# A change to a kernel

A Trainium2 kernel in raw Bass. Each change is traced through the code before it is run; then its result is given, and at the end why.

## The inputs

From the reference program:

~~~python
kernel_name = 'mk_adaln_d2_jaxref_r8_1b7aad'
~~~

The reference program's inputs, by name, type and shape:

~~~text
L0_attn_x: float32 [2, 1024, 128]
L0_attn_Wq: float32 [128, 128]
L0_attn_Wk: float32 [128, 128]
L0_attn_Wv: float32 [128, 128]
L0_ffn_cn_w1: float32 [128, 128]
L0_ffn_cn_b1: float32 [128]
L0_ffn_cn_w2: float32 [128, 64]
L0_ffn_cn_b2: float32 [64]
L0_ffn_cn_w3: float32 [64, 32]
L0_ffn_cn_b3: float32 [32]
L0_ffn_cn_w4: float32 [32, 1]
L0_ffn_cn_b4: float32 [1]
L0_ffn_gc_w1: float32 [128, 64]
L0_ffn_gc_b1: float32 [64]
L0_ffn_gc_w2: float32 [64, 32]
L0_ffn_gc_b2: float32 [32]
L0_ffn_gc_w3: float32 [32, 1]
L0_ffn_gc_b3: float32 [1]
L0_ffn_adaptive_range: float32 [1]
L0_c: float32 [2, 128]
L0_wmod: float32 [128, 768]
L1_attn_norm_w: float32 [2, 128]
L1_attn_in_proj_w: float32 [2, 512, 128]
L1_attn_conv_w: float32 [2, 256, 4]
L1_attn_conv_b: float32 [2, 256]
L1_attn_x_proj_w: float32 [2, 40, 256]
L1_attn_dt_w: float32 [2, 256, 8]
L1_attn_dt_b: float32 [2, 256]
L1_attn_A_log: float32 [2, 256, 16]
L1_attn_Dp: float32 [2, 256]
L1_attn_out_w: float32 [2, 128, 256]
L1_ffn_ln_gamma: float32 [128]
L1_ffn_ln_beta: float32 [128]
L1_ffn_router_w: float32 [128, 8]
L1_ffn_gate_up_w: float32 [8, 128, 1024]
L1_ffn_down_w: float32 [8, 512, 128]
L1_ffn_shared_gate_up_w: float32 [128, 256]
L1_ffn_shared_down_w: float32 [128, 128]
L1_c: float32 [2, 128]
L1_wmod: float32 [128, 768]
~~~

## The kernel

This version passes the check below. Parts that the changes do not touch are left out, as marked.

~~~python
from contextlib import ExitStack
import numpy as np
import concourse.bass as bass
from concourse import mybir
# ... lines 5 to 10 stand in the diff
P = 128
NB = 2
S = 1024
D = 128
TOK = NB * S
NT = TOK // P
TB = S // P
CH = 512
NC = TOK // CH
H, HD = 16, 8
BH = NB * H
DI, DS, DTR, KW = 256, 16, 8, 4
NBLK = DI // P
# ... lines 24 to 29 stand in the diff
NCK = 1 + (S - P) // STEP
assert P + (NCK - 1) * STEP == S
EPS = 1e-5
BETA = 0.6
CPL_COLS = ("cn_b1", "cn_b2", "cn_b3", "cn_w4", "cn_b4", "gc_b1", "gc_b2", "gc_w3", "gc_b3", "adaptive_range")
class Sig:
    def __init__(self, nc, ctx, name):
        self.sem = ctx.enter_context(nc.semaphore(name))
        self.n = 0
    def up(self, by=1):
        self.n += by
        return self.sem, by
    def at(self):
        return self.sem, self.n
class Ring:
    def __init__(self, nc, ctx):
        self.full = [ctx.enter_context(nc.semaphore(f"bank_full{k}")) for k in range(8)]
        self.free = [ctx.enter_context(nc.semaphore(f"bank_free{k}")) for k in range(8)]
        self.used = [0] * 8
        self.tiles, self.first, self.turn = [], 0, 0
    def bind(self, tiles, first=0):
        self.tiles, self.first, self.turn = tiles, first, 0
    def take(self):
        i = self.turn % len(self.tiles)
        self.turn += 1
        k = self.first + i
        use = self.used[k]
        self.used[k] += 1
        return Bank(self.tiles[i], (self.free[k], use), (self.full[k], use + 1), (self.free[k], use + 1))
class Bank:
    def __init__(self, ps, open_, full, left):
        self.ps, self.open, self.full, self.left = ps, open_, full, left
def wait_from(engine, sem, n):
    if n > 0:
        engine.wait_ge(sem, n)
def build(nc, A, out):
    ctx = ExitStack()
    with ctx:
        K = Kernel(nc, ctx, A, out)
# ... lines 69 to 74 left out
class Kernel:
    def __init__(self, nc, ctx, A, out):
        self.nc, self.ctx, self.A, self.out = nc, ctx, A, out
        self.pe, self.ve, self.ac, self.po, self.sp = nc.tensor, nc.vector, nc.scalar, nc.gpsimd, nc.sync
        self.ring = Ring(nc, ctx)
    def sb(self, scope, name, shape, dt=F32):
        return scope.enter_context(self.nc.sbuf_tensor(name, shape, dt))
    def banks(self, scope, name, n, first=0, wide=1):
        shape = [P, CH] if wide == 1 else [P, wide, CH]
        return [scope.enter_context(self.nc.psum_tensor(f"{name}{k}", shape, F32)) for k in range(n)]
    def sig(self, name):
        return Sig(self.nc, self.ctx, name)
# ... lines 87 to 93 left out
    def constants(self):
        A, ctx, pe, ve, ac, po, sp = self.A, self.ctx, self.pe, self.ve, self.ac, self.po, self.sp
        sb = lambda n, s, d=F32: self.sb(ctx, n, s, d)
        self.X = sb("x", [P, NT, D])
        self.HT = sb("h_t", [P, TOK])
        self.N = sb("normed", [P, NT, D])
        self.ident = sb("ident", [P, P])
        self.identb = sb("identb", [P, P], BF16)
        self.half = sb("minus_half", [P, NT])
# ... lines 103 to 111 left out
        self.mrow = [sb(f"mod_row{l}", [P, NB, 6, D]) for l in range(2)]
# ... lines 113 to 115 left out
        self.in_k = self.sig("in_ident")
        self.in_w = self.sig("in_weights")
# ... lines 118 to 121 left out
        self.ln_stats, self.ln_aggr, self.ln_eps, self.ln_root, self.normed = (
            self.sig(n) for n in ("ln_stats", "ln_aggr", "ln_eps", "ln_root", "normed"))
        self.mod_v, self.mod_g = self.sig("mod_vector"), self.sig("mod_gpsimd")
        for l in range(2):
            ac.dma_start(self.cT[l][:], A[f"cT{l}"]).then_inc(*self.in_c[l].up(16))
            ac.dma_start(self.wmod[l][:], A[f"L{l}_wmod"]).then_inc(*self.in_c[l].up(16))
        for b in range(NB):
            sp.dma_start(self.X[:, b * TB:(b + 1) * TB, :],
                         A["L0_attn_x"][b].rearrange("(k p) d -> p k d", p=P)).then_inc(*self.in_x[b].up(16))
        sp.dma_start(self.ident[:], A["k_ident"]).then_inc(*self.in_k.up(16))
        po.memset(self.half[:], -0.5).then_inc(*self.const_set.up())
        self.half_set = self.const_set.at()
        ac.wait_ge(*self.in_k.at())
        ac.activation(self.identb[:], self.ident[:], ACT.Copy).then_inc(*self.identb_set.up())
    def ac_silu_c(self, l):
        self.ac.wait_ge(*self.in_c[l].at())
        self.ac.activation(self.sil[l][:], self.cT[l][:], ACT.Silu).then_inc(*self.silu_c.up())
    def pe_mod_cols(self, l):
        pe, bank = self.pe, self.ring.take()
# ... lines 141 to 149 left out
        ve, m, step = self.ve, self.mcol[l], self.col_step
# ... lines 151 to 171 left out
        pe, ve, ac = self.pe, self.ve, self.ac
# ... lines 173 to 193 left out
    def po_finish_rows(self, l, rows_in):
        po, step, n = self.po, self.gate_rows, NB * D
        row = lambda i: self.mrow[l][:, :, i, :]
# ... lines 197 to 204 left out
        po = self.po
# ... lines 206 to 211 left out
    def layer_norm(self, src, ready):
        ve = self.ve
        def ve_stats(b):
            for m in ready[b]:
                ve.wait_ge(*m)
            tiles = range(b * TB, (b + 1) * TB)
# ... lines 218 to 234 left out
    def turn(self, normed, scale, bias, extra=(), to=None):
        pe, ve, ac = self.pe, self.ve, self.ac
        def pe_turn(c, bank):
            wait_from(pe, *bank.open)
            for j in range(4):
                pe.wait_ge(*normed[4 * c + j])
                mm = pe.transpose(bank.ps[:, j * P:(j + 1) * P], self.N[:, 4 * c + j, :], self.ident[:])
            mm.then_inc(bank.full[0], 1)
        def ac_turn(c, bank, dst):
            for m in extra:
                ac.wait_ge(*m)
            ac.wait_ge(*bank.full)
            ac.activation(dst, bank.ps[:], ACT.Identity, scale=scale(c // 2),
                          bias=bias(c // 2) if bias else 0.0).then_inc(bank.left[0], 1)
        def ve_turn(c, bank, dst):
            for m in extra:
                ve.wait_ge(*m)
            ve.wait_ge(*bank.full)
            if bias:
                ve.tensor_scalar(dst, bank.ps[:], scale(c // 2), bias(c // 2), ALU.mult, ALU.add).then_inc(
                    bank.left[0], 1)
            else:
                ve.tensor_scalar(dst, bank.ps[:], scale(c // 2), None, ALU.mult).then_inc(bank.left[0], 1)
        done = []
        pe.wait_ge(*self.in_k.at())
        for c in range(NC):
            bank = self.ring.take()
            pe_turn(c, bank)
            (ac_turn, ve_turn)[c % 2](c, bank, to(c) if to else self.HT[:, c * CH:(c + 1) * CH])
            done.append(bank.left)
        return done
    PARTS = ((0, TB), (TB, 3 * TB // 2), (3 * TB // 2, NT))
    def add_gated(self, src, l, i, ready):
        ve, po = self.ve, self.po
        def gated(engine, step, lo, hi, marks):
            b, n = lo // TB, hi - lo
            for m in marks:
                engine.wait_ge(*m)
            row = self.mrow[l][:, b, i:i + 1, :].to_broadcast([P, n, D])
            engine.tensor_tensor(src[:, lo:hi, :], src[:, lo:hi, :], row, ALU.mult).then_inc(*step.up())
            engine.wait_ge(*step.at())
            engine.tensor_tensor(self.X[:, lo:hi, :], self.X[:, lo:hi, :], src[:, lo:hi, :], ALU.add).then_inc(
                *step.up())
            return step.at()
        done = []
        for k, (lo, hi) in enumerate(self.PARTS):
            done.append(gated(po, self.mod_g, lo, hi, ready[k]) if k == 2 else gated(ve, self.mod_v, lo, hi, ready[k]))
        return done
    def mod_rows(self, dst, src, l, shift, normed):
        ve, po = self.ve, self.po
        def shifted(engine, step, lo, hi):
            b, n = lo // TB, hi - lo
            row = lambda i: self.mrow[l][:, b, i:i + 1, :].to_broadcast([P, n, D])
# ... lines 288 to 294 left out
        for k, (lo, hi) in enumerate(self.PARTS):
            done.append(shifted(po, self.mod_g, lo, hi) if k == 2 else shifted(ve, self.mod_v, lo, hi))
        return done
    def attention(self):
        nc, A, pe, ve, ac, po, sp = self.nc, self.A, self.pe, self.ve, self.ac, self.po, self.sp
        with ExitStack() as scope:
# ... lines 301 to 343 left out
            SC = float(HD) ** -0.5
# ... lines 345 to 615 left out
        A, pe, ve, ac, sp = self.A, self.pe, self.ve, self.ac, self.sp
# ... lines 617 to 797 left out
    def mamba(self):
        nc, A, pe, ve, ac, po, sp = self.nc, self.A, self.pe, self.ve, self.ac, self.po, self.sp
        with ExitStack() as scope:
# ... lines 801 to 885 left out
            for l in range(NL):
                with ExitStack() as pre:
                    self.ring.bind(self.banks(pre, f"m{l}_ps", 4))
                    wide = [pre.enter_context(nc.psum_tensor(f"m{l}_wide{k}", [P, S], F32)) for k in range(2)]
# ... lines 890 to 900 left out
        ve, step = self.ve, self.tri_set
# ... lines 902 to 912 left out
        ve, ac = self.ve, self.ac
        N, ssq = self.N, self.stat[:, :, 0]
# ... lines 915 to 931 left out
    def mamba_inputs(self, l, wide, xm_ready, rms, in_w):
        pe, ve, ac, po, sp = self.pe, self.ve, self.ac, self.po, self.sp
        N, hp, xb, zs, delta, du, dr = self.N, self.hp, self.xb, self.zs, self.delta, self.du, self.dr
        iw, xw, cw, cb, dtw, nw, ring = self.iw, self.xw, self.cw, self.cb, self.dtw, self.nw, self.ring
# ... lines 936 to 942 left out
        normed = []
# ... lines 944 to 950 left out
        ht = self.turn(normed, lambda b: nw[:, l:l + 1], None, (in_w,),
                       to=lambda c: hp[:, chunk[c][0], KW - 1 + chunk[c][1]:KW - 1 + chunk[c][1] + CH])
# ... lines 953 to 958 left out
        conv, low, mids, read_low, dx = {}, {}, {}, {}, {}
# ... lines 960 to 1106 left out
        def pe_du_turn(b, c, n, bank):
# ... lines 1108 to 1110 left out
            for i in range(n):
                for blk in range(NBLK):
                    lo, to = (c + i) * STEP, i * DI + blk * P
# ... lines 1114 to 1169 left out
        def turn_time(b):
            bank = ring.take()
            pe_b_turn(b, bank)
            ready = [ve_b_turn(b, bank)]
# ... lines 1174 to 1178 left out
            banks = []
# ... lines 1180 to 1183 left out
        for c in range(NC):
# ... lines 1185 to 1187 left out
            summed = ve_taps(c, bank)
# ... lines 1189 to 1207 left out
        for engine in (pe, ac, po, ve, sp):
            for m in last:
                engine.wait_ge(*m)
    def mamba_out(self, l, last_y):
        pe, ve, ring = self.pe, self.ve, self.ring
        zs, ow = self.zs, self.ow
        def pe_out(c, bank):
# ... lines 1215 to 1217 left out
            for j in range(4):
                t = 4 * c + j
                b, off = t // TB, (t % TB) * P
# ... lines 1221 to 1236 left out
    def mamba_scan(self, l):
        nc, pe, ve, ac, po, sp = self.nc, self.pe, self.ve, self.ac, self.po, self.sp
        with ExitStack() as scope:
            vps = [scope.enter_context(nc.psum_tensor(f"v{l}_{k}", [P, S], F32)) for k in range(NBLK)]
            hps = scope.enter_context(nc.psum_tensor(f"h{l}", [P, S], F32))
            yps = scope.enter_context(nc.psum_tensor(f"y{l}", [P, S], F32))
# ... lines 1243 to 1252 left out
            def sp_c_row(b, n):
# ... lines 1254 to 1256 left out
                sp.dma_start(csb[g % 3][:], self.c_dram[l, b, n:n + 1, :].to_broadcast([P, S])).then_inc(
                    *c_in[g % 3].up(16))
            def ac_filter(b, n):
                g = state(b, n)
                wait_from(ac, vmm.sem, NBLK * (g - 2))
                for c in range(NCK):
                    lo = c * STEP + DS if c else 0
                    w = ac.activation(wf[g % 3][:, lo:c * STEP + P], tri[min(c, 1)][:], ACT.Copy,
                                      scale=self.bT[b][:, c, n:n + 1])
                w.then_inc(*wset.up())
            def ac_decay(b, n):
                for blk in range(NBLK):
                    u = NBLK * state(b, n) + blk
                    wait_from(ac, hs.sem, u - 3)
                    ac.activation(da[u % 4], delta[:, blk, b, :], ACT.Exp,
                                  scale=am[:, l, blk, n:n + 1]).then_inc(*decay.up())
# ... lines 1273 to 1278 left out
            def po_skip(b):
                wait_from(po, gated.sem, NBLK * (NB * l + b))
                po.tensor_scalar(yacc, xb[:, 1, b, :], self.dp[:, l, 1:2], None, ALU.mult).then_inc(*skip.up())
# ... lines 1282 to 1290 left out
            def ve_scan(b, n, blk):
# ... lines 1292 to 1296 left out
                ve.tensor_tensor_scan((hps[:], hh)[blk], da[u % 4], vps[blk][:], 0.0, ALU.mult, ALU.add).then_inc(*hs.up())
            def ve_output(b, n):
# ... lines 1299 to 1302 left out
                ve.tensor_tensor(yp[0], hps[:], csb[g % 3][:], ALU.mult).then_inc(*ys.up())
            def po_output(b, n):
# ... lines 1305 to 1308 left out
                po.tensor_tensor(yp[1], hh, csb[g % 3][:], ALU.mult).then_inc(*yg.up())
# ... lines 1310 to 1313 left out
                po.tensor_tensor(yacc, yacc, yp[1], ALU.add).then_inc(*added.up())
            def pe_sum(b, n):
                pe.wait_ge(ys.sem, state(b, n) + 1)
                for c in range(2):
                    mm = pe.matmul(yps[:, c * CH:(c + 1) * CH], self.ident[:], yp[0][:, c * CH:(c + 1) * CH],
                                   start=False, stop=(n == DS - 1), skip_group_check=True)
                mm.then_inc(*ysum.up())
            def ve_gate(b, blk):
                ve.wait_ge((ysum, added)[blk].sem, state(b, DS - 1) + 1)
                y = (yps[:], yacc)[blk]
                ve.tensor_tensor(zs[:, blk, b, :], zs[:, blk, b, :], y, ALU.mult).then_inc(*gated.up())
# ... lines 1325 to 1334 left out
            for g, (b, n) in enumerate(states):
# ... lines 1336 to 1354 left out
                if g + 1 < len(states):
                    pe_momentum(*states[g + 1], 1)
            for blk in range(NBLK):
                y_ready[NB - 1] = ve_gate(NB - 1, blk)
            return y_ready
    def experts(self):
        nc, A, pe, ve, ac, po, sp = self.nc, self.A, self.pe, self.ve, self.ac, self.po, self.sp
        with ExitStack() as scope:
            sb = lambda n, s, d=F32: self.sb(scope, n, s, d)
            in_w = self.in_w
            gam, bet = sb("ln_gamma", [P, 1]), sb("ln_beta", [P, 1])
            rw, iota = sb("router_w", [P, E]), sb("iota", [P, E])
            sgu, sdn = sb("shared_gate_up", [P, 2 * P]), sb("shared_down", [P, D])
# ... lines 1368 to 1573 stand in the diff
        for b in range(NB):
            for m in marks[b]:
                sp.wait_ge(*m)
            sp.dma_start(self.out[b].rearrange("(k p) d -> p k d", p=P),
                         self.X[:, b * TB:(b + 1) * TB, :]).then_inc(*stored.up(16))
        sp.wait_ge(*stored.at())
def _layout(inputs):
    f = {k: np.ascontiguousarray(v) for k, v in inputs.items()}
    a = {"L0_attn_x": f["L0_attn_x"]}
    for l in range(2):
        a[f"cT{l}"] = f[f"L{l}_c"].T
        a[f"L{l}_wmod"] = f[f"L{l}_wmod"]
    for n in "qkv":
# ... lines 1587 to 1603 left out
    a["out_wT"] = m["out_w"].transpose(2, 0, 1).reshape(NBLK, P, NL, D).transpose(1, 0, 2, 3)
# ... lines 1605 to 1607 left out
    a["gate_up_w"] = f["L1_ffn_gate_up_w"]
    a["down_w"] = f["L1_ffn_down_w"].reshape(E, FB, P, D).transpose(0, 2, 1, 3)
# ... lines 1610 to 1615 left out
    for to, frm, sign in ((0, 2, 1.0), (1, 3, -1.0), (2, 0, -1.0), (3, 1, 1.0)):
# ... lines 1617 to 1619 left out
    a["k_iota"] = np.tile(np.arange(E, dtype=np.float32), (P, 1))
# ... lines 1621 to 1632 left out
~~~

## The check

Each version is built for the chip and then run in the instruction-level simulator with its race detector on. The run must end, and the outputs must be finite and agree with the reference within bounds. A version can fail by a data race, a semaphore race, a deadlock, NaN or inf, wrong values, a read of memory that it has not written, or a refusal by the build. The simulator fills memory that was never written with NaN and refuses most reads of bytes that still belong to an earlier tile. The race detector takes semaphore waits and drains, with what follows from them, as order. Queue order serves between TensorE's matmuls and transposes, except in the row-tile case below; on another engine it does not order a compute instruction's write after an earlier compute instruction's read, whatever the distance. It also counts as data races, when nothing orders them, two engines on one PSUM bank and 32-partition quadrant, reads included; two matmuls from different row tiles of one tiling mode into one bank and quadrant; and two Pool instructions in which different Q7 cores both read or both write the same 16 partitions, the cores being counted from each operand's start partition. A wait on an engine's compute instruction covers its earlier compute instructions. Most reads of SBUF or PSUM bytes last written under another tensor's name are refused, padding included.

## Change 1, to the kernel above

~~~diff
--- before.py
+++ after.py
@@ -5,6 +5,7 @@
 F32 = mybir.dt.float32
 BF16 = mybir.dt.bfloat16
 U32 = mybir.dt.uint32
+I32 = mybir.dt.int32
 ALU = mybir.AluOpType
 ACT = mybir.ActivationFunctionType
 AX_X = mybir.AxisListType.X
@@ -24,6 +25,7 @@
 NL = 2
 E, FF = 8, 512
 FB = FF // P
+NTILE = (2 * TOK + E * (P - 1)) // P
 R2 = 2 * DS
 LOW = slice(3 * R2, 3 * R2 + DTR)
 STEP = P - DS
@@ -1368,206 +1370,413 @@
             for t, n in ((gam, "ln_gamma"), (bet, "ln_beta"), (rw, "router_w"), (iota, "k_iota"),
                          (sgu, "shared_gate_up_w"), (sdn, "shared_down_w")):
                 ac.dma_start(t[:], A[n]).then_inc(*in_w.up(16))
-            gu = [sb(f"gate_up{s}", [P, 2 * FF]) for s in range(2)]
-            dn = [sb(f"down{s}", [P, FB, D]) for s in range(2)]
+            gu_all = sb("gate_up_all", [P, E * 2 * FF])
+            dn_all = sb("down_all", [P, E * FF])
+            gu = [sb(f"gate_up{s}", [P, 2 * FF]) for s in range(3)]
+            dn = [sb(f"down{s}", [P, FF]) for s in range(3)]
             hm = sb("moe_in", [P, NT, D])
-            acc = sb("moe_out", [P, NT, D])
+            acc = sb("moe_shared", [P, NT, D])
             lg = sb("logits", [P, NT, E])
             top = sb("top_values", [P, NT, 8])
             idx = sb("top_index", [P, NT, 8], U32)
             idf = sb("top_index_f", [P, NT, 8])
-            comb = sb("combine", [P, E, NT])
-            e2, w1, w2 = sb("exp_second", [P, NT]), sb("weight1", [P, NT]), sb("weight2", [P, NT])
+            e2, wt = sb("exp_second", [P, NT]), sb("weights", [P, 2 * NT])
             mk = [sb(f"mask{i}", [P, NT, E]) for i in range(2)]
-            gc = [sb(f"gate{i}", [P, CH]) for i in range(2)]
-            sg = [sb(f"silu_gate{i}", [P, CH]) for i in range(2)]
-            act = [sb(f"hidden{i}", [P, FB, CH]) for i in range(2)]
-            got = [self.sig(f"expert_in{s}") for s in range(2)]
-            gu_mm, clip, gate, hid, dn_mm, summed = (
-                self.sig(n) for n in ("gate_up_mm", "clipped", "gate_silu", "hidden", "down_mm", "summed"))
-            sh_gate, top_step, exp2 = (self.sig(n) for n in ("shared_silu", "top_step", "exp_second_done"))
-            def sp_fetch(e, s):
-                wait_from(sp, dn_mm.sem, NC * (e - 1))
-                sp.dma_start(gu[s][:], A["gate_up_w"][e:e + 1].rearrange("a d f -> (a d) f")).then_inc(*got[s].up(16))
-                sp.dma_start(dn[s][:], A["down_w"][e:e + 1].rearrange("a p k d -> (a p) k d")).then_inc(*got[s].up(16))
-            sp_fetch(0, 0)
+            both, off = sb("mask_both", [P, NT, E]), sb("offset", [P, E, NT])
+            tot, inc, first = (sb(n, [P, E, NT]) for n in ("tile_count", "count_to", "not_first"))
+            more, nte, end, base = sb("more_tiles", [P, E, NT]), *(sb(n, [P, E]) for n in ("tiles", "tile_end", "tile_base"))
+            slot, sloti, pos = sb("slot", [P, 2 * NT]), sb("slot_i", [P, 2 * NT], I32), sb("slot_pos", [P, 2 * NT])
+            ones, before = sb("ones", [P, P]), sb("before", [P, P])
+            at_p, at_t = sb("at_pos", [P, P]), sb("at_tile", [P, NTILE])
+            code, trash = sb("code", [P, 2 * NT]), sb("trash_row", [P, 1])
+            A1, B1 = sb("one_hot_pos", [P, 2 * NT, P]), sb("one_hot_tile", [P, 2 * NT, 2, NTILE])
+            past, eid = sb("past", [P, NTILE, E]), sb("expert_of", [P, NTILE], I32)
+            eidf, low, high = (sb(n, [P, NTILE]) for n in ("expert_of_f", "row_low", "row_high"))
+            src, dst = sb("row_from", [P, NTILE], U32), sb("row_to", [P, NTILE], U32)
+            ws = sb("slot_weight", [P, NTILE])
+            got = A1[:].rearrange("p (i t) d -> p i t d", i=2)
+            shg, shu = hm[:].rearrange("p t d -> p (t d)"), sb("shared_up", [P, TOK])[:]
+            xg = [sb(f"tile_rows{s}", [P, D]) for s in range(3)]
+            xt = [sb(f"tile_t{s}", [P, P]) for s in range(2)]
+            gc = [sb(f"gate{s}", [P, CH]) for s in range(2)]
+            sg = [sb(f"silu_gate{s}", [P, CH]) for s in range(2)]
+            hd = [sb(f"hidden{s}", [P, CH]) for s in range(2)]
+            yo = [sb(f"tile_out{s}", [P, D]) for s in range(3)]
+            n_dram = nc.dram_tensor("moe_normed", (TOK, D), F32, kind="Internal").ap()
+            y_dram = nc.dram_tensor("moe_out_rows", (2 * TOK + P, D), F32, kind="Internal").ap()
+            (w_in, n_put, fixed, route, exp2, sh_step, weigh, x_mm, x_out, w_copy, d_copy, up_mm, clip, gate, hid, dn_mm,
+             y_out, y_in, mixed) = (self.sig(n) for n in (
+                "experts_in", "normed_put", "route_const", "route", "exp_second_done", "shared_step", "weigh", "x_mm", "x_out",
+                "gate_up_copy", "down_copy", "gate_up_mm", "clipped", "gate_silu", "hidden", "down_mm", "y_out", "y_in",
+                "mixed"))
+            x_in = [self.sig(f"x_in{s}") for s in range(3)]
+            y_put = [self.sig(f"y_put{s}") for s in range(3)]
+            for e in range(E):
+                sp.dma_start(gu_all[:, e * 2 * FF:(e + 1) * 2 * FF],
+                             A["gate_up_w"][e:e + 1].rearrange("a d f -> (a d) f")).then_inc(*w_in.up(16))
+                sp.dma_start(dn_all[:, e * FF:(e + 1) * FF].rearrange("p (k d) -> p k d", k=FB),
+                             A["down_w"][e:e + 1].rearrange("a p k d -> (a p) k d")).then_inc(*w_in.up(16))
+            def po_constants():
+                po.iota(at_p[:], [[1, P]], base=0, channel_multiplier=0, allow_small_or_imprecise_dtypes=True).then_inc(
+                    *fixed.up())
+                po.iota(at_t[:], [[P, NTILE]], base=0, channel_multiplier=0, allow_small_or_imprecise_dtypes=True).then_inc(
+                    *fixed.up())
+                po.iota(code[:], [[P, 2 * NT]], base=1, channel_multiplier=1, allow_small_or_imprecise_dtypes=True).then_inc(
+                    *fixed.up())
+                po.iota(trash[:], [[1, 1]], base=2 * TOK + 1, channel_multiplier=1,
+                        allow_small_or_imprecise_dtypes=True).then_inc(*fixed.up())
+                po.memset(ones[:], 1.0).then_inc(*fixed.up())
+                po.memset(first[:], 1.0).then_inc(*fixed.up())
+                po.wait_ge(*fixed.at())
+                po.memset(first[:, :, 0:1], 0.0).then_inc(*fixed.up())
+            def ve_constants():
+                ve.wait_ge(*fixed.at())
+                ve.wait_ge(*self.in_k.at())
+                ve.tensor_tensor_scan(before[:], ones[:], self.ident[:], 0.0, ALU.mult, ALU.add).then_inc(*route.up())
+                ve.wait_ge(*route.at())
+                ve.tensor_tensor(before[:], before[:], self.ident[:], ALU.subtract).then_inc(*route.up())
+                return route.at()
+            po_constants()
             normed = self.layer_norm(self.X, [self.x_parts[0:1], self.x_parts[1:3]])
             m = self.mod_rows(hm, self.N, 1, 3, normed)
             normed = self.layer_norm(hm, [m, m])
-            with ExitStack() as pre:
-                ring = self.ring
-                ring.bind(self.banks(pre, "moe_ps", 8))
-                ac.wait_ge(*in_w.at())
-                ht = self.turn(normed, lambda b: gam[:], lambda b: bet[:], (in_w.at(),))
-                pe.wait_ge(*in_w.at())
-                hidden, opened = [None] * NC, []
-                def pe_shared_up(c, half, bank):
+            for b in range(NB):
+                sp.wait_ge(*normed[(b + 1) * TB - 1])
+                sp.dma_start(n_dram[b * S:(b + 1) * S].rearrange("(k p) d -> p k d", p=P),
+                             self.N[:, b * TB:(b + 1) * TB, :]).then_inc(*n_put.up(16))
+            pre = scope.enter_context(ExitStack())
+            ring = self.ring
+            ring.bind(self.banks(pre, "moe_ps", 8))
+            ac.wait_ge(*in_w.at())
+            ht = self.turn(normed, lambda b: gam[:], lambda b: bet[:], (in_w.at(),))
+            pe.wait_ge(*in_w.at())
+            ruled = ve_constants()
+            def pe_logits(bank):
+                for c in range(NC):
                     pe.wait_ge(*ht[c])
-                    wait_from(pe, *bank.open)
-                    pe.matmul(bank.ps[:], sgu[:, half * P:(half + 1) * P], self.HT[:, c * CH:(c + 1) * CH],
-                              start=True, stop=True).then_inc(bank.full[0], 1)
-                def ve_shared_clip(c, bank):
-                    ve.wait_ge(*bank.full)
-                    if c > 1:
-                        ve.wait_ge(sh_gate.sem, c - 1)
-                    ve.tensor_scalar(gc[c % 2][:], bank.ps[:], -10.0, 10.0, ALU.max, ALU.min).then_inc(bank.left[0], 1)
-                def ac_shared_silu(c, bank):
-                    ac.wait_ge(*bank.left)
-                    if c > 1:
-                        ac.wait_ge(*hidden[c - 2])
-                    ac.activation(sg[c % 2][:], gc[c % 2][:], ACT.Silu).then_inc(*sh_gate.up())
-                def ve_shared_hidden(c, bank):
-                    ve.wait_ge(*bank.full)
-                    ve.wait_ge(*sh_gate.at())
-                    ve.tensor_tensor(act[0][:, c, :], sg[c % 2][:], bank.ps[:], ALU.mult).then_inc(bank.left[0], 1)
-                    hidden[c] = bank.left
-                def shared_up(c):
-                    g, u = ring.take(), ring.take()
-                    pe_shared_up(c, 0, g)
-                    pe_shared_up(c, 1, u)
-                    ve_shared_clip(c, g)
-                    ac_shared_silu(c, g)
-                    ve_shared_hidden(c, u)
-                def pe_logits(bank):
-                    for c in range(NC):
-                        pe.wait_ge(*ht[c])
-                    wait_from(pe, *bank.open)
-                    for t in range(NT):
-                        mm = pe.matmul(bank.ps[:, t * E:(t + 1) * E], self.HT[:, t * P:(t + 1) * P], rw[:],
-                                       start=True, stop=True)
-                    mm.then_inc(bank.full[0], 1)
-                def ve_logits(bank):
-                    ve.wait_ge(*bank.full)
-                    ve.tensor_copy(lg[:].rearrange("p t e -> p (t e)"), bank.ps[:, 0:NT * E]).then_inc(bank.left[0], 1)
-                def pe_shared_down(c, bank):
-                    pe.wait_ge(*hidden[c])
-                    wait_from(pe, *bank.open)
-                    for j in range(4):
-                        mm = pe.matmul(bank.ps[:, j * P:(j + 1) * P], act[0][:, c, j * P:(j + 1) * P], sdn[:],
-                                       start=True, stop=True)
-                    mm.then_inc(bank.full[0], 1)
-                def ac_shared_out(c, bank):
-                    ac.wait_ge(*bank.full)
-                    ac.activation(acc[:, 4 * c:4 * c + 4, :].rearrange("p k d -> p (k d)"), bank.ps[:],
-                                  ACT.Copy).then_inc(bank.left[0], 1)
-                    opened.append(bank.left)
-                def ve_top():
-                    for t in range(NT):
-                        ve.max(top[:, t, :], lg[:, t, :]).then_inc(*top_step.up())
-                    ve.wait_ge(*top_step.at())
-                    for t in range(NT):
-                        ve.max_index(idx[:, t, :], top[:, t, :], lg[:, t, :]).then_inc(*top_step.up())
-                    found = top_step.at()
-                    ve.tensor_tensor(e2[:], top[:, :, 1], top[:, :, 0], ALU.subtract).then_inc(*top_step.up())
-                    return found
-                def ac_second():
-                    ac.wait_ge(*top_step.at())
-                    ac.activation(e2[:], e2[:], ACT.Exp).then_inc(*exp2.up())
-                def ve_combine(found):
-                    ve.wait_ge(*found)
-                    ve.tensor_copy(idf[:].rearrange("p t e -> p (t e)"), idx[:].rearrange("p t e -> p (t e)")).then_inc(
-                        *top_step.up())
-                    ve.wait_ge(*exp2.at())
-                    ve.tensor_scalar(w2[:], e2[:], 1.0, None, ALU.add).then_inc(*top_step.up())
-                    ve.wait_ge(*top_step.at())
-                    ve.reciprocal(w1[:], w2[:]).then_inc(*top_step.up())
-                    ve.wait_ge(*top_step.at())
-                    ve.tensor_tensor(w2[:], e2[:], w1[:], ALU.mult).then_inc(*top_step.up())
-                    ve.wait_ge(*top_step.at())
-                    for i, w in ((0, w1), (1, w2)):
-                        ve.tensor_tensor(mk[i][:], idf[:, :, i:i + 1].to_broadcast([P, NT, E]),
-                                         iota[:][:, None, :].to_broadcast([P, NT, E]), ALU.is_equal).then_inc(
-                                             *top_step.up())
-                        ve.wait_ge(*top_step.at())
-                        ve.tensor_tensor(mk[i][:], mk[i][:], w[:][:, :, None].to_broadcast([P, NT, E]),
-                                         ALU.mult).then_inc(*top_step.up())
-                    ve.wait_ge(*top_step.at())
-                    ve.tensor_tensor(comb[:].rearrange("p e t -> p t e"), mk[0][:], mk[1][:], ALU.add).then_inc(
-                        *top_step.up())
-                shared_up(0)
-                shared_up(1)
-                bank = ring.take()
-                pe_logits(bank)
-                shared_up(2)
-                shared_up(3)
-                ve_logits(bank)
-                logits = bank.left
-                for c in range(NC):
+                wait_from(pe, *bank.open)
+                for t in range(NT):
+                    mm = pe.matmul(bank.ps[:, t * E:(t + 1) * E], self.HT[:, t * P:(t + 1) * P], rw[:],
+                                   start=True, stop=True)
+                mm.then_inc(bank.full[0], 1)
+            def ve_logits(bank):
+                ve.wait_ge(*bank.full)
+                ve.tensor_copy(lg[:].rearrange("p t e -> p (t e)"), bank.ps[:, 0:NT * E]).then_inc(bank.left[0], 1)
+            def ve_top(ready):
+                ve.wait_ge(*ready)
+                for t in range(NT):
+                    ve.max(top[:, t, :], lg[:, t, :]).then_inc(*route.up())
+                ve.wait_ge(*route.at())
+                for t in range(NT):
+                    ve.max_index(idx[:, t, :], top[:, t, :], lg[:, t, :]).then_inc(*route.up())
+                ve.tensor_tensor(e2[:], top[:, :, 1], top[:, :, 0], ALU.subtract).then_inc(*route.up())
+                self.second = route.at()
+                ve.wait_ge(*route.at())
+                ve.tensor_copy(idf[:].rearrange("p t e -> p (t e)"), idx[:].rearrange("p t e -> p (t e)")).then_inc(
+                    *route.up())
+                ve.wait_ge(*route.at())
+                for i in range(2):
+                    ve.tensor_tensor(mk[i][:], idf[:, :, i:i + 1].to_broadcast([P, NT, E]),
+                                     iota[:][:, None, :].to_broadcast([P, NT, E]), ALU.is_equal).then_inc(*route.up())
+                ve.wait_ge(*route.at())
+                ve.tensor_tensor(both[:], mk[0][:], mk[1][:], ALU.add).then_inc(*route.up())
+                return route.at()
+            def ac_second():
+                ac.wait_ge(*self.second)
+                ac.activation(e2[:], e2[:], ACT.Exp).then_inc(*exp2.up())
+            def ve_weights():
+                w1, w2 = wt[:, 0:NT], wt[:, NT:]
+                ve.wait_ge(*exp2.at())
+                ve.tensor_scalar(w2, e2[:], 1.0, None, ALU.add).then_inc(*weigh.up())
+                ve.wait_ge(*weigh.at())
+                ve.reciprocal(w1, w2).then_inc(*weigh.up())
+                ve.wait_ge(*weigh.at())
+                ve.tensor_tensor(w2, e2[:], w1, ALU.mult).then_inc(*weigh.up())
+            def pe_counts(masks, bank):
+                pe.wait_ge(*masks)
+                pe.wait_ge(*ruled)
+                wait_from(pe, *bank.open)
+                flat = both[:].rearrange("p t e -> p (t e)")
+                pe.matmul(bank.ps[:, 0:P], before[:], flat, start=True, stop=True)
+                pe.matmul(bank.ps[:, P:2 * P], ones[:], flat, start=True, stop=True).then_inc(bank.full[0], 1)
+            def ve_places(bank):
+                flat = lambda t: t[:].rearrange("p e t -> p (e t)")
+                ve.wait_ge(*bank.full)
+                ve.tensor_copy(tot[:].rearrange("p e t -> p t e"),
+                               bank.ps[:, P:2 * P].rearrange("p (t e) -> p t e", e=E)).then_inc(*route.up())
+                ve.wait_ge(*route.at())
+                ve.tensor_tensor_scan(flat(inc), flat(first), flat(tot), 0.0, ALU.mult, ALU.add).then_inc(*route.up())
+                ve.wait_ge(*route.at())
+                ve.tensor_tensor(more[:], inc[:, :, NT - 1:NT].to_broadcast([P, E, NT]),
+                                 at_t[:, None, 0:NT].to_broadcast([P, E, NT]), ALU.is_gt).then_inc(*route.up())
+                ve.tensor_tensor(off[:], inc[:], tot[:], ALU.subtract).then_inc(*route.up())
+                ve.wait_ge(*route.at())
+                ve.tensor_reduce(nte[:], more[:], AX_X, ALU.add).then_inc(*route.up())
+                ve.tensor_tensor(off[:], off[:], bank.ps[:, 0:P].rearrange("p (t e) -> p e t", e=E), ALU.add).then_inc(
+                    bank.left[0], 1)
+                ve.wait_ge(*route.at())
+                ve.tensor_tensor_scan(end[:], ones[:, 0:E], nte[:], 0.0, ALU.mult, ALU.add).then_inc(*route.up())
+                ve.wait_ge(*route.at())
+                ve.tensor_tensor(base[:], end[:], nte[:], ALU.subtract).then_inc(*route.up())
+                ve.wait_ge(*route.at())
+                ve.wait_ge(*bank.left)
+                ve.scalar_tensor_tensor(out=off[:], in0=base[:][:, :, None].to_broadcast([P, E, NT]), scalar=float(P),
+                                        in1=off[:], op0=ALU.mult, op1=ALU.add).then_inc(*route.up())
+                ve.wait_ge(*route.at())
+                for i in range(2):
+                    ve.tensor_tensor(mk[i][:], mk[i][:], off[:].rearrange("p e t -> p t e"), ALU.mult).then_inc(*route.up())
+                ve.wait_ge(*route.at())
+                for i in range(2):
+                    ve.tensor_reduce(slot[:, i * NT:(i + 1) * NT], mk[i][:], AX_X, ALU.add).then_inc(*route.up())
+                ve.wait_ge(*route.at())
+                ve.tensor_copy(sloti[:], slot[:]).then_inc(*route.up())
+                ve.wait_ge(*route.at())
+                ve.tensor_scalar(sloti[:], sloti[:], P - 1, None, ALU.bitwise_and).then_inc(*route.up())
+                ve.wait_ge(*route.at())
+                ve.tensor_copy(pos[:], sloti[:]).then_inc(*route.up())
+                ve.wait_ge(*route.at())
+                ve.tensor_tensor(slot[:], slot[:], pos[:], ALU.subtract).then_inc(*route.up())
+            def ve_one_hots():
+                both_k = lambda t, n: t[:, :, None].to_broadcast([P, 2 * NT, n])
+                ve.wait_ge(*route.at())
+                ve.wait_ge(*weigh.at())
+                ve.tensor_tensor(B1[:, :, 0, :], both_k(slot[:], NTILE), at_t[:, None, :].to_broadcast([P, 2 * NT, NTILE]),
+                                 ALU.is_equal).then_inc(*route.up())
+                ve.wait_ge(*route.at())
+                ve.tensor_tensor(B1[:, :, 1, :], B1[:, :, 0, :], both_k(wt[:], NTILE), ALU.mult).then_inc(*route.up())
+                ve.wait_ge(*route.at())
+                ve.tensor_tensor(B1[:, :, 0, :], B1[:, :, 0, :], both_k(code[:], NTILE), ALU.mult).then_inc(*route.up())
+                marks, n = [], 8
+                for q in range(0, 2 * NT, n):
+                    ve.tensor_tensor(A1[:, q:q + n, :], pos[:, q:q + n, None].to_broadcast([P, n, P]),
+                                     at_p[:, None, :].to_broadcast([P, n, P]), ALU.is_equal).then_inc(*route.up())
+                    marks += [route.at()] * n
+                return marks
+            def ve_expert_of():
+                ve.wait_ge(*route.at())
+                ve.tensor_scalar(end[:], end[:], float(P), None, ALU.mult).then_inc(*route.up())
+                ve.wait_ge(*route.at())
+                ve.tensor_tensor(past[:], at_t[:, :, None].to_broadcast([P, NTILE, E]),
+                                 end[:][:, None, :].to_broadcast([P, NTILE, E]), ALU.is_ge).then_inc(*route.up())
+                ve.wait_ge(*route.at())
+                ve.tensor_reduce(eidf[:], past[:], AX_X, ALU.add).then_inc(*route.up())
+                ve.wait_ge(*route.at())
+                ve.tensor_scalar(eid[:], eidf[:], float(E - 1), None, ALU.min).then_inc(*route.up())
+                return route.at()
+            def pe_slots(marks, bank):
+                wait_from(pe, *bank.open)
+                for i in range(2 * NT):
+                    pe.wait_ge(*marks[i])
+                    mm = pe.matmul(bank.ps[:, 0:2 * NTILE], A1[:, i, :], B1[:, i].rearrange("p a j -> p (a j)"),
+                                   start=(i == 0), stop=(i == 2 * NT - 1))
+                mm.then_inc(bank.full[0], 1)
+            def ve_rows(bank):
+                num = bank.ps[:, 0:NTILE]
+                ve.wait_ge(*bank.full)
+                ve.tensor_scalar(low[:], num, -1.0, 0.0, ALU.add, ALU.max).then_inc(*route.up())
+                ve.wait_ge(*route.at())
+                ve.tensor_scalar(high[:], low[:], float(TOK), float(TOK), ALU.is_ge, ALU.mult).then_inc(*route.up())
+                ve.wait_ge(*route.at())
+                ve.tensor_tensor(src[:], low[:], high[:], ALU.subtract).then_inc(*route.up())
+                rows_from = route.at()
+                ve.wait_ge(*route.at())
+                ve.tensor_scalar(high[:], num, 0.0, trash[:], ALU.is_equal, ALU.mult).then_inc(*route.up())
+                ve.tensor_copy(ws[:], bank.ps[:, NTILE:2 * NTILE]).then_inc(*route.up())
+                ve.wait_ge(*route.at())
+                ve.scalar_tensor_tensor(out=dst[:], in0=num, scalar=-1.0, in1=high[:], op0=ALU.add,
+                                        op1=ALU.add).then_inc(bank.left[0], 1)
+                return rows_from, bank.left
+            def pe_shared_up(c, half, bank):
+                wait_from(pe, *bank.open)
+                pe.matmul(bank.ps[:], sgu[:, half * P:(half + 1) * P], self.HT[:, c * CH:(c + 1) * CH],
+                          start=True, stop=True).then_inc(bank.full[0], 1)
+            def ac_shared_up(c, half, bank):
+                ac.wait_ge(*bank.full)
+                ac.activation((shg, shu)[half][:, c * CH:(c + 1) * CH], bank.ps[:], ACT.Copy).then_inc(bank.left[0], 1)
+            def shared_up(c):
+                for half in range(2):
                     bank = ring.take()
-                    pe_shared_down(c, bank)
-                    ac_shared_out(c, bank)
-                ve.wait_ge(*logits)
-                found = ve_top()
-                ac_second()
-                ve_combine(found)
-            for m in hidden + opened + [logits]:
-                pe.wait_ge(*m)
-                ac.wait_ge(*m)
-                ve.wait_ge(*m)
-            ve.wait_ge(*top_step.at())
-            gups = scope.enter_context(nc.psum_tensor("gate_up_ps", [P, 3, 2, CH], F32))
-            dps = scope.enter_context(nc.psum_tensor("down_ps", [P, 2, CH], F32))
-            def pe_up(u, e, c, f, kf, behind):
-                st, s = FB * u + f, e % 2
-                if c == 0 and f == 0:
-                    pe.wait_ge(got[s].sem, 32 * (e // 2 + 1))
-                wait_from(pe, hid.sem, st - behind)
-                for j in range(2):
-                    mm = pe.matmul(gups[:, kf, j, :], gu[s][:, j * FF + f * P:j * FF + (f + 1) * P],
-                                   self.HT[:, c * CH:(c + 1) * CH], start=True, stop=True)
-                mm.then_inc(*gu_mm.up())
-            def ve_clip(st, f, kf):
-                ve.wait_ge(gu_mm.sem, st + 1)
-                wait_from(ve, gate.sem, st - 1)
-                ve.tensor_scalar(gc[f % 2][:], gups[:, kf, 0, :], -10.0, 10.0, ALU.max, ALU.min).then_inc(*clip.up())
-            def ac_silu(st, f):
-                ac.wait_ge(clip.sem, st + 1)
-                wait_from(ac, hid.sem, st - 1)
-                ac.activation(sg[f % 2][:], gc[f % 2][:], ACT.Silu).then_inc(*gate.up())
-            def ve_hidden(u, c, f, kf):
-                ve.wait_ge(gate.sem, FB * u + f + 1)
-                wait_from(ve, dn_mm.sem, u - 1)
-                ve.tensor_tensor(act[c % 2][:, f, :], sg[f % 2][:], gups[:, kf, 1, :], ALU.mult).then_inc(*hid.up())
-            def pe_down(u, s, c):
-                pe.wait_ge(hid.sem, FB * (u + 1))
-                wait_from(pe, summed.sem, 4 * (u - 1))
-                for j in range(4):
-                    for f in range(FB):
-                        mm = pe.matmul(dps[:, c % 2, j * P:(j + 1) * P], act[c % 2][:, f, j * P:(j + 1) * P],
-                                       dn[s][:, f, :], start=(f == 0), stop=(f == FB - 1))
-                mm.then_inc(*dn_mm.up())
-            def ve_add_up(u, e, c):
-                ve.wait_ge(dn_mm.sem, u + 1)
+                    pe_shared_up(c, half, bank)
+                    ac_shared_up(c, half, bank)
+                return bank.left
+            def ve_shared_clip(ready):
+                ve.wait_ge(*ready)
+                ve.tensor_scalar(shg, shg, -10.0, 10.0, ALU.max, ALU.min).then_inc(*sh_step.up())
+            def ac_shared_silu():
+                ac.wait_ge(*sh_step.at())
+                ac.activation(shg, shg, ACT.Silu).then_inc(*sh_step.up())
+            def ve_shared_hidden():
+                ve.wait_ge(*sh_step.at())
+                ve.tensor_tensor(shu, shu, shg, ALU.mult).then_inc(*sh_step.up())
+            def pe_shared_down(c, bank):
+                pe.wait_ge(*sh_step.at())
+                wait_from(pe, *bank.open)
                 for j in range(4):
                     t = 4 * c + j
-                    wait_from(ve, summed.sem, 4 * u)
-                    ve.scalar_tensor_tensor(out=acc[:, t, :], in0=dps[:, c % 2, j * P:(j + 1) * P],
-                                            scalar=comb[:, e, t:t + 1], in1=acc[:, t, :], op0=ALU.mult,
-                                            op1=ALU.add).then_inc(*summed.up())
-            k, late = 0, None
-            for e in range(E):
-                for c in range(NC):
-                    u = NC * e + c
+                    mm = pe.matmul(bank.ps[:, j * P:(j + 1) * P], shu[:, t * P:(t + 1) * P], sdn[:], start=True, stop=True)
+                mm.then_inc(bank.full[0], 1)
+            def ac_shared_out(c, bank):
+                ac.wait_ge(*bank.full)
+                ac.activation(acc[:, 4 * c:4 * c + 4, :].rearrange("p k d -> p (k d)"), bank.ps[:],
+                              ACT.Copy).then_inc(bank.left[0], 1)
+                return bank.left
+            bank = ring.take()
+            pe_logits(bank)
+            ve_logits(bank)
+            masks = ve_top(bank.left)
+            ac_second()
+            shared_up(0)
+            shared_up(1)
+            bank = ring.take()
+            pe_counts(masks, bank)
+            ve_weights()
+            ve_places(bank)
+            counted = bank.left
+            shared_up(2)
+            shared_in = shared_up(3)
+            hot = ve_one_hots()
+            experts_known = ve_expert_of()
+            bank = ring.take()
+            pe_slots(hot, bank)
+            ve_shared_clip(shared_in)
+            rows_from, rows_to = ve_rows(bank)
+            ac_shared_silu()
+            ve_shared_hidden()
+            shared = []
+            for c in range(NC):
+                bank = ring.take()
+                pe_shared_down(c, bank)
+                shared.append(ac_shared_out(c, bank))
+            for mark in (*shared, counted, rows_to, shared_in):
+                pe.wait_ge(*mark)
+            pre.close()
+            xps = scope.enter_context(nc.psum_tensor("tile_t_ps", [P, 2, CH], F32))
+            gups = scope.enter_context(nc.psum_tensor("gate_up_ps", [P, 2, 2, CH], F32))
+            yps = scope.enter_context(nc.psum_tensor("down_ps", [P, 2, CH], F32))
+            def po_gather(j):
+                s = j % 3
+                wait_from(po, x_mm.sem, j - 2)
+                po.indirect_dma_start(xg[s][:], None, n_dram, bass.IndirectOffsetOnAxis(src[:, j:j + 1], 0)).then_inc(
+                    *x_in[s].up(16))
+            def pe_tile_turn(j):
+                pe.wait_ge(x_in[j % 3].sem, 16 * (j // 3 + 1))
+                wait_from(pe, x_out.sem, j - 1)
+                pe.transpose(xps[:, j % 2, 0:P], xg[j % 3][:], self.ident[:]).then_inc(*x_mm.up())
+            def ve_tile_turn(j):
+                ve.wait_ge(x_mm.sem, j + 1)
+                wait_from(ve, up_mm.sem, 2 * (j - 1))
+                ve.tensor_scalar(xt[j % 2][:], xps[:, j % 2, 0:P], gam[:], bet[:], ALU.mult, ALU.add).then_inc(*x_out.up())
+            def ac_weights(j):
+                e = ac.value_load(eid[0:1, j:j + 1], min_val=0, max_val=E - 1)
+                wait_from(ac, up_mm.sem, 2 * (j - 2))
+                ac.activation(gu[j % 3][:], gu_all[:, bass.ds(e * (2 * FF), 2 * FF)], ACT.Copy).then_inc(*w_copy.up())
+            def ve_weights_down(j):
+                e = ve.value_load(eid[0:1, j:j + 1], min_val=0, max_val=E - 1)
+                wait_from(ve, dn_mm.sem, j - 2)
+                ve.tensor_copy(dn[j % 3][:], dn_all[:, bass.ds(e * FF, FF)]).then_inc(*d_copy.up())
+            def pe_up(j):
+                pe.wait_ge(x_out.sem, j + 1)
+                pe.wait_ge(w_copy.sem, j + 1)
+                wait_from(pe, hid.sem, j - 1)
+                for half in range(2):
                     for f in range(FB):
-                        pe_up(u, e, c, f, k % 3, 2)
-                        ve_clip(FB * u + f, f, k % 3)
-                        ac_silu(FB * u + f, f)
-                        if late:
-                            ve_hidden(*late)
-                        late = (u, c, f, k % 3)
-                        if f == 1:
-                            if u:
-                                pe_down(u - 1, ((u - 1) // NC) % 2, (c - 1) % NC)
-                                ve_add_up(u - 1, (u - 1) // NC, (c - 1) % NC)
-                            if c == 0 and e + 1 < E:
-                                sp_fetch(e + 1, (e + 1) % 2)
-                        k += 1
-            ve_hidden(*late)
-            u = NC * E - 1
-            pe_down(u, 1, NC - 1)
-            ve_add_up(u, E - 1, NC - 1)
-            ready = [summed.at()]
-            self.x_parts = self.add_gated(acc, 1, 5, [ready, ready, ready])
+                        mm = pe.matmul(gups[:, j % 2, half, f * P:(f + 1) * P],
+                                       gu[j % 3][:, half * FF + f * P:half * FF + (f + 1) * P], xt[j % 2][:],
+                                       start=True, stop=True)
+                    mm.then_inc(*up_mm.up())
+            def ve_clip(j):
+                ve.wait_ge(up_mm.sem, 2 * j + 1)
+                wait_from(ve, gate.sem, j - 1)
+                ve.tensor_scalar(gc[j % 2][:], gups[:, j % 2, 0, :], -10.0, 10.0, ALU.max, ALU.min).then_inc(*clip.up())
+            def ac_silu(j):
+                ac.wait_ge(clip.sem, j + 1)
+                wait_from(ac, hid.sem, j - 1)
+                ac.activation(sg[j % 2][:], gc[j % 2][:], ACT.Silu).then_inc(*gate.up())
+            def ve_hidden(j):
+                ve.wait_ge(gate.sem, j + 1)
+                ve.wait_ge(up_mm.sem, 2 * j + 2)
+                wait_from(ve, dn_mm.sem, j - 1)
+                ve.tensor_tensor(hd[j % 2][:], sg[j % 2][:], gups[:, j % 2, 1, :], ALU.mult).then_inc(*hid.up())
+            def pe_down(j):
+                pe.wait_ge(hid.sem, j + 1)
+                pe.wait_ge(d_copy.sem, j + 1)
+                wait_from(pe, y_out.sem, j - 1)
+                for f in range(FB):
+                    mm = pe.matmul(yps[:, j % 2, 0:D], hd[j % 2][:, f * P:(f + 1) * P], dn[j % 3][:, f * D:(f + 1) * D],
+                                   start=(f == 0), stop=(f == FB - 1))
+                mm.then_inc(*dn_mm.up())
+            def ac_tile_out(j):
+                ac.wait_ge(dn_mm.sem, j + 1)
+                if j >= 3:
+                    ac.wait_ge(y_put[j % 3].sem, 16 * (j // 3))
+                ac.activation(yo[j % 3][:], yps[:, j % 2, 0:D], ACT.Copy, scale=ws[:, j:j + 1]).then_inc(*y_out.up())
+            def po_scatter(j):
+                s = j % 3
+                po.wait_ge(y_out.sem, j + 1)
+                po.indirect_dma_start(y_dram, bass.IndirectOffsetOnAxis(dst[:, j:j + 1], 0), yo[s][:], None).then_inc(
+                    *y_put[s].up(16))
+            def ve_add_shared(t):
+                row = self.mrow[1][:, t // TB, 5, :]
+                ve.tensor_tensor(acc[:, t, :], acc[:, t, :], row, ALU.mult).then_inc(*mixed.up())
+                ve.wait_ge(*mixed.at())
+                ve.tensor_tensor(self.X[:, t, :], self.X[:, t, :], acc[:, t, :], ALU.add).then_inc(*mixed.up())
+            for engine in (ac, ve):
+                engine.wait_ge(*experts_known)
+                engine.wait_ge(*w_in.at())
+            ac.wait_ge(*rows_to)
+            ve.wait_ge(*shared[-1])
+            po.wait_ge(*n_put.at())
+            po.wait_ge(*rows_from)
+            for j in range(3):
+                po_gather(j)
+                ac_weights(j)
+            po.wait_ge(*rows_to)
+            for j in range(2):
+                pe_tile_turn(j)
+                ve_tile_turn(j)
+                ve_weights_down(j)
+            pe_up(0)
+            ve_clip(0)
+            ac_silu(0)
+            ve_hidden(0)
+            for j in range(NTILE):
+                if j + 2 < NTILE:
+                    pe_tile_turn(j + 2)
+                    ve_tile_turn(j + 2)
+                if j + 3 < NTILE:
+                    ac_weights(j + 3)
+                if j + 1 < NTILE:
+                    pe_up(j + 1)
+                    ve_clip(j + 1)
+                    ac_silu(j + 1)
+                    ve_hidden(j + 1)
+                pe_down(j)
+                if j + 2 < NTILE:
+                    ve_weights_down(j + 2)
+                ac_tile_out(j)
+                if 4 <= j < 4 + NT:
+                    ve_add_shared(j - 4)
+                if j + 3 < NTILE:
+                    po_gather(j + 3)
+                po_scatter(j)
+            def sp_rows(b):
+                for i in range(2):
+                    lo = i * TOK + b * S
+                    sp.dma_start(got[:, i, b * TB:(b + 1) * TB, :],
+                                 y_dram[lo:lo + S].rearrange("(k p) d -> p k d", p=P)).then_inc(*y_in.up(16))
+            def add_rows(engine, lo, hi):
+                engine.wait_ge(*y_in.at())
+                engine.tensor_tensor(got[:, 0, lo:hi, :], got[:, 0, lo:hi, :], got[:, 1, lo:hi, :], ALU.add).then_inc(
+                    *mixed.up())
+                return [mixed.at()]
+            for s in range(3):
+                sp.wait_ge(*y_put[s].at())
+            for b in range(NB):
+                sp_rows(b)
+            ve.wait_ge(*mixed.at())
+            po.wait_ge(*mixed.at())
+            ready = [add_rows(po if k == 2 else ve, lo, hi) for k, (lo, hi) in enumerate(self.PARTS)]
+            self.x_parts = self.add_gated(got[:, 0], 1, 5, ready)
     def store(self):
         sp, stored = self.sp, self.sig("stored")
         marks = (self.x_parts[0:1], self.x_parts[1:3])
~~~

### Trace

1. The diff in order.
- Header: `I32`, and `NTILE = (2*2048 + 8*127)//128` = 5112//128 = 39.
- Buffers: resident `gu_all` and `dn_all`, three-slot `gu`, `dn`, `xg`, `yo`, two-slot `xt`, `gc`, `sg`, `hd`, and routing tables. `A1` is viewed as `got` and `hm` as `shg`. DRAM gains `n_dram` and `y_dram`.
- Signals: nineteen single ones plus `x_in[3]` and `y_put[3]`.
- Constants on Pool and Vector, then the `n_dram` store, logits, top two, counts, slots and row numbers. The shared expert follows in whole-width steps.
- `pre.close()`, then new PSUM tensors of 2+4+2 banks.
- A 39-tile loop: gather, transpose, up, clip, silu, hidden, down, scatter.
- Tail: `sp_rows`, `add_rows`, `add_gated(got[:, 0], ...)`.

2. Are 39 tiles enough? The sum of ceil(n_e/128) is at most (4096+1016)/128, floored to 39. `at_t[:, None, 0:NT]` tests count > 128t for t up to 15, and one expert gets at most 2048 rows, so 16 tiles. Enough.

3. Constants. `code[p,i]` = 1+p+128i, that is row+1, offset by 2048 for the second choice. `before` is a running sum of the identity minus the identity, so `before[k,m]`=1 for k<m, which gives an exclusive count as lhsT. `first` is 0 at each expert's tile 0, so the scan restarts there. `po.wait_ge(*fixed.at())` separates the two memsets of `first`.

4. Slot arithmetic. `off` = inc − tot + in-tile rank + 128·base. Both masks multiply it and are reduced into `slot`. `pos` is the low seven bits and `slot − pos` is 128·tile. Each dependent Vector step has `ve.wait_ge(*route.at())` before it. The one step that signals on the bank (`off` plus PSUM) is followed by `ve.wait_ge(*bank.left)` before the next use. `end` is overwritten in `ve_expert_of` only after a `route` wait covering the read for `base`. Ordered.

5. Row numbers. An empty slot has num=0: low=max(−1,0)=0, src=0, high=4097+p, dst=4096+p, at most 4223 < 4224. For num=4096: low=4095, high=2048, src=2047, dst=4095. Every row 0..4095 of `y_dram` is named once, so the later `sp_rows` reads no unwritten row.

6. Trash rows. Could two scatters write row 4096+p while both are in flight? Tiles 37 and 38 both may be empty; scatter 38 waits only for `y_out`, and `y_put` is waited three tiles later. The Trainium skill's DMA page says two DMAs through the same engine are not ordered, so nothing printed orders these writes. They happen only on padding rows chosen by data, and how the detector sees rows picked at run time is not shown. This stays an open possibility.

7. Ring banks: the turn takes 0-3, logits 4, shared 5,6,7,0, counts 1, shared 2,3,4,5, slots 6, down 7,0,1,2. PE waits on `shared`, `counted`, `rows_to`, `shared_in` before the new tensors. Vector's rows read is last on Vector and ACT's copies are in `shared`. Reuse is closed.

8. Aliases. `shg` covers `hm`; ACT first writes it after a shared matmul that follows `pe_logits`, which waits on all of `ht`, hence on the norm of `hm`. `got` covers `A1`; SP writes it only after all `y_put`, which follow `rows_to`, which follows `pe_slots`. Both hold. `sh_step` goes 1 by Vector, 2 by ACT after a wait at 1, 3 by Vector after a wait at 2, so a shared signal here is serial.

9. Loop by hand. j=0 start: gathers 0-2, turns 0-1, `pe_up(0)`. In the loop `pe_tile_turn(2)` needs x_in[2]≥16 and x_out≥1; `ve_tile_turn(2)` needs up_mm≥2, from `pe_up(0)`. `pe_up(1)` needs x_out≥2, w_copy≥2. `pe_down(0)` needs hid≥1, d_copy≥1. Middle j=10: `pe_up(11)` needs hid≥10, `ve_hidden(11)` needs dn_mm≥10 from `pe_down(9)`, `ac_weights(13)` needs up_mm≥22 from up(10), `ac_tile_out(10)` needs y_put[1]≥48, scatters 1,4,7. Last j=38: down waits hid≥39, and scatter 38 waits y_out≥39. Every wait names earlier-issued work, so no cycle.

10. Slot reuse: `gu` at j waits up_mm≥2(j−2), tile j−3 finished; `dn` waits dn_mm≥j−2; `xt`, `gc`, `sg`, `hd` at distance two wait for j−2. `gups` halves are separate banks, so Vector clips half 0 while PE fills half 1 without a collision.

11. Dynamic reads: `value_load(eid[0:1, j:j+1])` on ACT and Vector follows `experts_known` and `w_in`, 256 in all, a full count. Registers used by 39 loads per engine cannot be judged from the printed lines. Whether `po_constants` and the early weight DMAs overlap live mamba bytes lies in left-out lines.

12. `mixed`. `ve_add_shared` runs for t=0..15 with two increments each: 32, all from Vector. Then both Vector and Pool wait `mixed.at()` = 32 and `y_in`=64. The `ready` line calls `add_rows` with `po if k == 2 else ve`, and each call does `.then_inc(*mixed.up())`: Vector's k=0 is recorded as 33, Vector's k=1 as 34, Pool's k=2 as 35. Is any wait between Vector's and Pool's increments? Only `y_in` and 32, which both engines pass together. None orders them.

13. Consequence. In `add_gated`, Vector waits `mixed ≥ 33` before multiplying `got[:, 0, 0:8]`. If Pool's add lands first, its increment brings `mixed` to 33 while Vector's own add of that part has not completed. Then the multiply may read stale data. The wait at 34 for k=1 is equally open: Vector's first plus Pool's also make 34. Only Pool's wait for 35 needs all three. The later part keeps `self.mod_v` and `self.mod_g` apart, one per engine, which this tail does not do. The two increments are unordered on every schedule.

14. Weighing. The arithmetic, PSUM reuse and pipeline hold. The trash-row writes of step 6 are a possible DRAM race that depends on data and on how the check models scattered rows. The `mixed` signal is certain from the printed lines: a wait at 33 that either engine's increment can meet. The forecast is a semaphore race on `mixed`, with a DRAM data race as the second candidate.

Verdict before the run: it fails with a semaphore race (chance of passing: 10 in 100).

### Result

The version failed with a data race.

~~~text
RaceCondition: Single-core race (core 0)
WRITE(moe_out_rows) without proper synchronization with prior op WRITE(moe_out_rows) that updates y_put0 to 176, but this WRITE only waited on y_put0 >= 160. Both are SDMA packets (numbered per (queue, engine) ring, over the whole run, in the order their producers registered them): prior is packet #64 on SWDGE queue 0 (qPoolDynamic) engine 12; current is packet #66 on SWDGE queue 0 (qPoolDynamic) engine 12: same ring (engine 12), but no packet from #64 up to (not including) #66 carries DMB or WB, and a bit on the later packet itself orders nothing before it. Remedy: DMB or WB on the earlier pa [cut]
Prior Instruction I-15758 :  PL DMACopy out=[dt.float32@moe_out_rows_set:[[128, 4224], [1, 128]]] in=[dt.float32@tile_out0_set:[[128, 128], [1, 128]], dt.uint32@row_to_set+30:[[39, 128], [1, 1]], R[Pool_last_index_15756]] queue=qPoolDynamic mode=Copy oob_is_err=True cce_op=AluOpType.bypass single_packet=False ant_dge_precooked=False  update:S[y_put0]+=16
Current Instruction I-15837 :  PL DMACopy out=[dt.float32@moe_out_rows_set:[[128, 4224], [1, 128]]] in=[dt.float32@tile_out1_set:[[128, 128], [1, 128]], dt.uint32@row_to_set+31:[[39, 128], [1, 1]], R[Pool_last_index_15835]] queue=qPoolDynamic mode=Copy oob_is_err=True cce_op=AluOpType.bypass single_packet=False ant_dge_precooked=False  update:S[y_put1]+=16
~~~

## Trying a fix

Step 6 found it: scatters 30 (y_put0 to 176) and 31, which knows only y_put0 >= 160, share a row of moe_out_rows; the message is cut at its remedy. Each tile needs its own trash rows. Step 12's shared mixed is mended by signalling Pool's add on mod_g.

~~~diff
--- before.py
+++ after.py
@@ -1389,5 +1389,5 @@
             ones, before = sb("ones", [P, P]), sb("before", [P, P])
             at_p, at_t = sb("at_pos", [P, P]), sb("at_tile", [P, NTILE])
-            code, trash = sb("code", [P, 2 * NT]), sb("trash_row", [P, 1])
+            code, trash = sb("code", [P, 2 * NT]), sb("trash_row", [P, NTILE])
             A1, B1 = sb("one_hot_pos", [P, 2 * NT, P]), sb("one_hot_tile", [P, 2 * NT, 2, NTILE])
             past, eid = sb("past", [P, NTILE, E]), sb("expert_of", [P, NTILE], I32)
@@ -1404,5 +1404,5 @@
             yo = [sb(f"tile_out{s}", [P, D]) for s in range(3)]
             n_dram = nc.dram_tensor("moe_normed", (TOK, D), F32, kind="Internal").ap()
-            y_dram = nc.dram_tensor("moe_out_rows", (2 * TOK + P, D), F32, kind="Internal").ap()
+            y_dram = nc.dram_tensor("moe_out_rows", (2 * TOK + NTILE * P, D), F32, kind="Internal").ap()
             (w_in, n_put, fixed, route, exp2, sh_step, weigh, x_mm, x_out, w_copy, d_copy, up_mm, clip, gate, hid, dn_mm,
              y_out, y_in, mixed) = (self.sig(n) for n in (
@@ -1424,5 +1424,5 @@
                 po.iota(code[:], [[P, 2 * NT]], base=1, channel_multiplier=1, allow_small_or_imprecise_dtypes=True).then_inc(
                     *fixed.up())
-                po.iota(trash[:], [[1, 1]], base=2 * TOK + 1, channel_multiplier=1,
+                po.iota(trash[:], [[P, NTILE]], base=2 * TOK + 1, channel_multiplier=1,
                         allow_small_or_imprecise_dtypes=True).then_inc(*fixed.up())
                 po.memset(ones[:], 1.0).then_inc(*fixed.up())
@@ -1581,5 +1581,6 @@
                 rows_from = route.at()
                 ve.wait_ge(*route.at())
-                ve.tensor_scalar(high[:], num, 0.0, trash[:], ALU.is_equal, ALU.mult).then_inc(*route.up())
+                ve.scalar_tensor_tensor(out=high[:], in0=num, scalar=0.0, in1=trash[:], op0=ALU.is_equal,
+                                        op1=ALU.mult).then_inc(*route.up())
                 ve.tensor_copy(ws[:], bank.ps[:, NTILE:2 * NTILE]).then_inc(*route.up())
                 ve.wait_ge(*route.at())
@@ -1765,9 +1766,9 @@
                     sp.dma_start(got[:, i, b * TB:(b + 1) * TB, :],
                                  y_dram[lo:lo + S].rearrange("(k p) d -> p k d", p=P)).then_inc(*y_in.up(16))
-            def add_rows(engine, lo, hi):
+            def add_rows(engine, step, lo, hi):
                 engine.wait_ge(*y_in.at())
                 engine.tensor_tensor(got[:, 0, lo:hi, :], got[:, 0, lo:hi, :], got[:, 1, lo:hi, :], ALU.add).then_inc(
-                    *mixed.up())
-                return [mixed.at()]
+                    *step.up())
+                return [step.at()]
             for s in range(3):
                 sp.wait_ge(*y_put[s].at())
@@ -1776,5 +1777,6 @@
             ve.wait_ge(*mixed.at())
             po.wait_ge(*mixed.at())
-            ready = [add_rows(po if k == 2 else ve, lo, hi) for k, (lo, hi) in enumerate(self.PARTS)]
+            ready = [add_rows(*((po, self.mod_g) if k == 2 else (ve, mixed)), lo, hi)
+                     for k, (lo, hi) in enumerate(self.PARTS)]
             self.x_parts = self.add_gated(got[:, 0], 1, 5, ready)
     def store(self):
~~~

Tile j's empty slots now go to rows 4096+128j+p, at most 9087 of 9088, so no two scatters name one row and none needs an order. Vector alone raises mixed, and Pool alone is likely to raise mod_g. The table adds 152 bytes a partition, a small risk to an unseen space total. A further fault in the tail, which the failed run never reached, weighs more, yet a pass is likelier than not. Chance of passing: 77 in 100.

The patched version passed the check.

The run confirms that separate trash rows together with the split signal pass; it tested neither hunk alone, so the `mod_g` one is not proven, and the patched version was not run on a chip. The patch cures the conflict without a new wait and gives up only `y_dram` rows and 152 bytes per partition. That Pool alone raises `mod_g` rests partly on left-out lines. Another place to mend would be `po_scatter`, with a wait on the previous scatter. The try's "Each tile needs its own trash rows" is stricter than the code requires: scatter j+3 already follows the full count of scatter j through `ac_tile_out(j + 3)`, so three sets of trash rows taken by j % 3 would also do.

## Why change 1 failed

The rule is the Trainium skill's, on its DMA page: a write after an earlier write is unordered even in one ring, short of a wait for the full count. Before the change expert sums stayed in `acc`, ordered by `summed`, and nothing was scattered.

On a chip this pair is harmless: `sp_rows` reads only rows 0 to 4095, and whichever plain write lands in a trash row is never read. Only the checker objects.

The trace in hindsight. Step 6 found the writes but left them "an open possibility", depending on data. The total padding does not depend on data: 39·128 − 4096 = 896 empty slots. Tiles fill from position 0, so position 127 is empty in at least seven tiles, and the last two tiles are wholly empty unless 38 or 39 are used. An unordered pair was therefore nearly certain. Step 6 cited only tiles 37 and 38; yet at least 32 tiles are used, so tile 31 held real rows, and partly filled tiles collide too.

Step 14 then ranked the `mixed` fault first, although `po_scatter(j)` is issued in the loop and `add_rows` only after it. Step 12 stands by the code, and so does step 13 on the wait at 33, which Pool's increment can meet. Step 13 is wrong that the wait at 34 is "equally open" to stale data: before it, Vector waits on `mod_v` for its k=0 multiply in `add_gated`, and that wait covers Vector's earlier k=1 add. There the data is ordered. The failing run stopped earlier, so no run shows that fault. The patched version does not have it; there Vector keeps `mixed` and Pool signals on `self.mod_g`. Unlike the trash rows, that fault touches data that is used. No run shows stale data from it on a chip: Vector's k=1 add stands between its k=0 add and the k=0 multiply, and one intervening Vector instruction removed the stale read in the Trainium skill's measurement on its VectorE page.

To carry over. When a scatter sends unused slots to dump rows, count the unused slots and see whether two scatters in flight can name the same row; the race check counts such writes even if no one reads the row. When forecasting which fault the run reports first, put one that the loop reaches before one in the tail.
